# A change to a kernel

A Trainium2 kernel in raw Bass. Each change is traced through the code before it is run; then its result is given, and at the end why.

## The inputs

From the reference program:

~~~python
kernel_name = 'mk_vit_tower_postln_d1_tok_img768_r4_c78f6d'
~~~

The reference program's inputs, by name, type and shape:

~~~text
x: float32 [64, 3, 112, 112]
L0_tok_w0: float32 [12, 3, 3, 3]
L0_tok_s0: float32 [12]
L0_tok_b0: float32 [12]
L0_tok_wdw: float32 [588, 1, 3, 3]
L0_tok_sdw: float32 [588]
L0_tok_bdw: float32 [588]
L0_tok_wpw: float32 [588, 12, 1, 1]
L0_tok_spw: float32 [588]
L0_tok_bpw: float32 [588]
L0_tok_w1: float32 [48, 12, 4, 4]
L0_tok_s1: float32 [48]
L0_tok_b1: float32 [48]
L0_tok_w2: float32 [48, 48, 2, 2]
L0_tok_s2: float32 [48]
L0_tok_b2: float32 [48]
L0_tok_w3: float32 [192, 48, 2, 2]
L0_tok_s3: float32 [192]
L0_tok_b3: float32 [192]
L0_attn_W_qkv: float32 [192, 576]
L0_attn_b_qkv: float32 [576]
L0_attn_W_proj: float32 [192, 192]
L0_attn_b_proj: float32 [192]
L0_attn_W_gp: float32 [192, 49]
L0_attn_alpha: float32 []
L0_ffn_phi: float32 [4, 256, 192]
L0_ffn_w1: float32 [4, 192, 768]
L0_ffn_b1: float32 [4, 768]
L0_ffn_w2: float32 [4, 768, 192]
L0_ffn_b2: float32 [4, 192]
~~~

## The kernel

This version passes the check below. Parts that the changes do not touch are left out, as marked.

~~~python
from contextlib import ExitStack
import numpy as np
import concourse.bass as bass
from concourse import mybir
F32 = mybir.dt.float32
F32R = mybir.dt.float32r
ALU = mybir.AluOpType
ACT = mybir.ActivationFunctionType
AX_X = mybir.AxisListType.X
P = 128
IMAGES, CIN, SIDE = 64, 3, 112
GRID = 7
RS = SIDE // GRID
CH = 12
CB = P // RS
CR = CH - CB
REGIONS = GRID * GRID
HALF = IMAGES // 2
E = 192
EH = E // 2
C2 = 48
TOKENS = GRID * GRID
HALO = RS + 2
KX = CIN * HALO
KLO = 64
KS = KLO + KX
XW = SIDE + 2
GW = RS + 2
LAST_STEP = REGIONS + 1
NREG = HALF * RS
Q = RS // 4
SLOT = 64
TW = 441 + REGIONS + 588 + REGIONS
NP = GRID * CH * GRID
GROUPS = ((0, 4), (4, 7))
def strided_at(step):
    found = [(gy, 0) for gy in range(GRID) if step == GRID * gy + 6]
    return found + [(gy, 1) for gy in range(GRID) if step == min(GRID * gy + 9, LAST_STEP)]
def bank_sets():
    order = []
    for step in range(LAST_STEP + 1):
        if step < REGIONS:
            order.append(("c0", step))
        if 1 <= step <= REGIONS:
            order.append(("dw", step - 1))
        if step >= 2:
            order.append(("pw", step - 2))
        order += [("c1", x) for x in strided_at(step)]
    return {job: 3 * (n % 2) for n, job in enumerate(order)}
O_DW, O_BDW, O_PW, O_BPW = 0, 441, 490, 1078
TURN = (0, 1, 2)
def conv_phase(nc, a, XT, Y1, ident):
    x = a["x"]
    with ExitStack() as ctx:
        def sb(name, shape, dt=F32):
            return ctx.enter_context(nc.sbuf_tensor(name, shape, dt))
        def sem(name):
            return ctx.enter_context(nc.semaphore(name))
        space = Y1[:, :, :].rearrange("p j d -> p (j d)")
        X = sb("X", [KS, 2, HALF, XW])
        XS = sb("XS", [KS, 2, 2, HALF, HALO], F32R)
        XR = (slice(0, KX), slice(KLO, KS))
        G = sb("G", [P, 2, HALF, 3, RS])
        GQ = sb("GQ", [P, GRID + 1, 3 * NREG])
        DQ = sb("DQ", [P, 2, 3 * NREG])
        D0 = sb("D0", [P, 3, NREG])
        D = (D0, space[:, 4480:6016].rearrange("p (t n) -> p t n", t=3))
        H1 = space[:, 0:3584].rearrange("p (q b x) -> p q b x", q=4, b=HALF)
        H2 = space[:, 3584:4480].rearrange("p (h b x) -> p h b x", h=2, b=HALF)
        WD = sb("WD", [P, 2, 3, 3, 32])
        MD = sb("MD", [P, 3, 3, 3, RS])
        W0 = sb("W0", [KS, 2, 3, P], F32R)
        W0B = sb("W0B", [KS, 2, 3, P], F32R)
        WP = sb("WP", [P, 2, 7, 32])
        W1 = sb("W1", [P, 3, 4, 64])
        W2 = sb("W2", [P, 2, 2, 64])
        W3 = sb("W3", [P, 2, 2, 96])
        TAB = sb("TAB", [P, 3, O_BDW])
        TBD = sb("TBD", [P, 3, REGIONS])
        TQ = sb("TQ", [P, 3, NP])
        TQB = sb("TQB", [P, 2, REGIONS])
        mY = sb("mY", [P, 3, HALO])
        mYL = sb("mYL", [P, 3, 3, RS])
        mE = sb("mE", [P, 8, 4])
        mH = sb("mH", [P, 2, 4])
        mL = sb("mL", [P, 4])
        mX = sb("mX", [KS, HALO])
        mC = sb("mC", [P, CB])
        m2 = sb("m2", [P, 2])
        SEL = space[0:C2, 4480:5632].rearrange("p (s n) -> p s n", n=P)
        b0v = sb("b0v", [P, 2])
        b1v = sb("b1v", [P, 1])
        b2v = sb("b2v", [P, 1])
        b3v = sb("b3v", [96, 2])
        raw = space[0:96, 0:3584]
        T12 = raw[0:CH, 1344:1344 + TW]
        s12 = raw[0:CH, 2471:2471 + REGIONS + 588]
        w0s = sb("w0s", [CIN, CH, 9])
        s0s = sb("s0s", [CIN, CH])
        w1s = raw[0:C2, 0:192]
        w2s = raw[0:C2, 192:384]
        w3s = raw[:, 384:768].rearrange("o (h n) -> o h n", h=2)
        s123 = sb("s123", [96, 4])
        b0s = sb("b0s", [CH, 1])
        w1t = raw[0:C2, 3108:3300].rearrange("p (k o) -> p k o", k=4)
        w0c = sb("w0c", [CIN, 9, CH])
        zrow = sb("zrow", [1, SIDE])
        zero_row = sb("zero_row", [P, 1])
        ps = ctx.enter_context(nc.psum_tensor("ps", [P, 8, 512], F32))
        early = GQ[:, :, :].rearrange("p g n -> p (g n)")
        X0, X1 = (early[0:KS, 576 * s:576 * s + 576].rearrange("p (t c y) -> p t c y", t=3, y=RS) for s in range(2))
        mXF = early[0:KS, 2176:2752].rearrange("p (d c y) -> p d c y", d=3, y=RS)
        w2p = early[0:C2, 1152:1664].rearrange("o (y x c) -> o y x c", x=2, y=2)
        w3p = early[0:96, 1664:2176].rearrange("o (h x c) -> o h x c", h=2, x=2)
        CST_MASKS, CST_DONE = 21, 27
        SCALED = 46
        COPIED = SCALED + 1 + 15 + 2 + 2 + 4 + 7
        TRANSPOSED = COPIED + 6
        PREP_DONE = TRANSPOSED + 3
        HALVES = ((0, NP // 2), (NP // 2, NP))
        BANKS = bank_sets()
        x_cleared = sem("x_cleared")
        x_loaded = sem("x_loaded")
        x_hi = sem("x_hi")
        x_split = sem("x_split")
        par = sem("par")
        next_loaded = sem("next_loaded")
        cst = sem("cst")
        prep = sem("prep")
        tr = sem("tr")
        c0_mm = sem("c0_mm")
        c0_act = sem("c0_act")
        wd_ok = sem("wd_ok")
        wp_ok = sem("wp_ok")
        dw_mm = sem("dw_mm")
        dw_act = sem("dw_act")
        pw_mm = sem("pw_mm")
        pw_add = sem("pw_add")
        g3 = sem("g3")
        gx = (sem("gx_even"), sem("gx_odd"))
        dq = (sem("dq_even"), sem("dq_odd"))
        c1_mm = sem("c1_mm")
        c1_half = sem("c1_half")
        c1_act = sem("c1_act")
        c2_mm = sem("c2_mm")
        c2_act = sem("c2_act")
        c3_mm = sem("c3_mm")
        c3_dve = sem("c3_dve")
        chained = sem("chained")
        block = ctx.enter_context(nc.Block())
        NPAR = 24
        def wait(eng, s, n):
            if n > 0:
                eng.wait_ge(s, n)
        def strided_banks(gy, k):
            base = BANKS["c1", (gy, k)]
            return (base, base + 1, base + 2, 6 if base else 7)
        def residual(g, t):
            return GQ[:, g + 1, :].rearrange("p (b t x) -> p t b x", t=3, x=RS)[:, t]
        @block.sync
        def _(sp):
            def image_rows(gy, h, c):
                first, last = gy == 0, gy == GRID - 1
                src = x[h * HALF:(h + 1) * HALF, c]
                p = KLO * h + c * HALO
                dst = X[:, gy % 2, :, 1:1 + SIDE]
                sp.dma_start(dst[p + 1:p + 1 + RS], src[:, RS * gy:RS * gy + RS, :].rearrange("b y x -> y b x")).then_inc(x_loaded, 16)
                if not first:
                    sp.dma_start(dst[p:p + 1], src[:, RS * gy - 1:RS * gy, :].rearrange("b y x -> y b x")).then_inc(x_loaded, 16)
                if not last:
                    sp.dma_start(dst[p + HALO - 1:p + HALO],
                                 src[:, RS * gy + RS:RS * gy + RS + 1, :].rearrange("b y x -> y b x")).then_inc(x_loaded, 16)
                else:
                    sp.dma_start(dst[p + HALO - 1:p + HALO],
                                 zrow[0:1, :].unsqueeze(1).broadcast_to([1, HALF, SIDE])).then_inc(x_loaded, 16)
            sp.wait_ge(x_cleared, 1)
            for h in range(2):
                for c in range(CIN):
                    image_rows(0, h, c)
            for step in range(REGIONS + 1):
                gy, g = step // GRID, step % GRID
                if step < REGIONS:
                    sp.wait_ge(c0_act, 3 * (step + 1))
                    if gy and g < GRID - 1:
                        sp.wait_ge(c1_mm, 2 * (gy - 1) + (1 if g + 1 < GROUPS[0][1] else 2))
                    for q in range(4):
                        sp.dma_start(GQ[32 * q:32 * q + 32, g + 1, :],
                                     G[q:P:4, step % 2, :, :, :].rearrange("p b t x -> p (b t x)")).then_inc(gx[step % 2], 16)
                    if gy < GRID - 1 and g < 6:
                        if g == 0:
                            wait(sp, x_split, GRID * gy)
                            sp.wait_ge(x_cleared, 2)
                        image_rows(gy + 1, g // CIN, g % CIN)
                if step >= 1:
                    r = step - 1
                    sp.wait_ge(dw_act, 3 * (r + 1))
                    wait(sp, pw_mm, 3 * (r - 1))
                    for q in range(4):
                        sp.dma_start(DQ[32 * q:32 * q + 32, r % 2, :],
                                     D[r % 2][q:P:4, :, :].rearrange("p t n -> p (t n)")).then_inc(dq[r % 2], 16)
            sp.wait_ge(dq[1], 64 * (REGIONS // 2))
            load_attention_weights(sp.dma_start, a, Y1, next_loaded)
            sp.wait_ge(next_loaded, 16 * 4)
        @block.scalar
        def _(act):
            def param(dst, src):
                act.dma_start(dst, src, allow_slow_non_contiguous=True).then_inc(par, 16)
            param(w0s[:, :, :], a["w0"].rearrange("o c a b -> c o (a b)"))
            param(s0s[:, :], a["s0"].rearrange("(a o) -> a o", a=1).broadcast_to([CIN, CH]))
            param(T12[:, O_DW:O_BDW].rearrange("c (r t) -> c r t", t=9), a["wdw"].rearrange("(r c) u a b -> c r (u a b)", c=CH))
            param(s12[:, 0:REGIONS], a["sdw"].rearrange("(r c) -> c r", c=CH))
            param(T12[:, O_BDW:O_PW], a["bdw"].rearrange("(r c) -> c r", c=CH))
            param(T12[:, O_BPW:TW], a["bpw"].rearrange("(r c) -> c r", c=CH))
            param(T12[:, O_PW:O_BPW], a["wpw"].rearrange("q c u v -> c (q u v)"))
            param(s12[:, REGIONS:], a["spw"].rearrange("(a q) -> a q", a=1).broadcast_to([CH, 588]))
            param(b0s[:, :], a["b0"].rearrange("(c u) -> c u", u=1))
            param(w1s[:, :], a["w1"].rearrange("o c a b -> o (c a b)"))
            param(w2s[:, :], a["w2"].rearrange("o c a b -> o (c a b)"))
            param(w3s[:, :, :], a["w3"].rearrange("(h o) c a b -> o h (c a b)", h=2))
            param(s123[0:C2, 0:1], a["s1"].rearrange("(c u) -> c u", u=1))
            param(s123[0:C2, 1:2], a["s2"].rearrange("(c u) -> c u", u=1))
            param(s123[:, 2:4], a["s3"].rearrange("(h o) -> o h", h=2))
            param(b3v[:, :], a["b3"].rearrange("(h o) -> o h", h=2))
            for b, name in ((b1v, "b1"), (b2v, "b2")):
                for h in range(2):
                    param(b[64 * h:64 * h + C2, :], a[name].rearrange("(c u) -> c u", u=1))
                    param(b[64 * h + C2:64 * h + 64, :], a[name][0:16].rearrange("(c u) -> c u", u=1))
            act.wait_ge(prep, PREP_DONE)
            def first_gelu(r):
                act.wait_ge(c0_mm, r + 1)
                wait(act, dw_mm, r - 1)
                wait(act, gx[r % 2], 64 * (r // 2))
                for t in range(3):
                    act.activation(G[:, r % 2, :, t, :], ps[:, BANKS["c0", r] + t, :].rearrange("p (b x) -> p b x", x=RS),
                                   ACT.Gelu, bias=b0v[:, t // 2:t // 2 + 1]).then_inc(c0_act, 1)
            def depthwise_gelu(r):
                act.wait_ge(dw_mm, r + 1)
                wait(act, dq[r % 2], 64 * (r // 2))
                for t in range(3):
                    act.activation(D[r % 2][:, t, :], ps[:, BANKS["dw", r] + t, :], ACT.Gelu,
                                   bias=TBD[:, t, r:r + 1]).then_inc(dw_act, 1)
            def last_gelu(r):
                g = r % GRID
                for t in range(3):
                    act.wait_ge(pw_add, 3 * r + t + 1)
                    if g:
                        act.wait_ge(g3, 3 * r)
                    src = residual(g, t).rearrange("p b (x k) -> p k b x", k=4)
                    dst = GQ[:, g, NREG * t:NREG * t + NREG].rearrange("p (k b x) -> p k b x", k=4, b=HALF)
                    act.activation(dst, src, ACT.Gelu).then_inc(g3, 1)
            def strided_gelu(gy, k):
                lo, hi = GROUPS[k]
                act.wait_ge(c1_mm, 2 * gy + k + 1)
                for q in range(4):
                    src = ps[:, strided_banks(gy, k)[q], 0:P * (hi - lo)].rearrange("p (g b x) -> p g b x", g=hi - lo, b=HALF)
                    dst = H1[:, q, :, 4 * lo:4 * hi].rearrange("p b (g x) -> p g b x", g=hi - lo)
                    act.activation(dst, src, ACT.Gelu, bias=b1v[:, 0:1]).then_inc(c1_act, 1)
            def second_gelu(gy):
                for h in range(2):
                    act.wait_ge(c2_mm, gy + 1)
                    act.activation(H2[:, h, :, :], ps[:, 6 + h, 0:448].rearrange("p (b x) -> p b x", b=HALF),
                                   ACT.Gelu, bias=b2v[:, 0:1]).then_inc(c2_act, 1)
            for step in range(LAST_STEP + 1):
                if step < REGIONS:
                    first_gelu(step)
                if step >= 10 and step % GRID == 3:
                    second_gelu(step // GRID - 1)
                if 1 <= step <= REGIONS:
                    depthwise_gelu(step - 1)
                if step >= 2:
                    last_gelu(step - 2)
                for gy, k in strided_at(step):
                    strided_gelu(gy, k)
            second_gelu(GRID - 1)
        @block.gpsimd
        def _(pool):
            n = [0]
            def step(ins):
                n[0] += 1
                ins.then_inc(cst, 1)
                pool.wait_ge(cst, n[0])
            def mark(v, pattern, base, slope):
                step(pool.affine_select(out=v, in_=v, compare_op=ALU.not_equal, fill=1.0, base=base,
                                        pattern=pattern, channel_multiplier=slope))
            pool.memset(zrow[:, :], 0.0)
            pool.memset(X[:, 0, :, :], 0.0).then_inc(x_cleared, 1)
            pool.wait_ge(x_cleared, 1)
            step(pool.memset(ident[:, :], 0.0))
            mark(ident[:, :], [[-1, P]], 0, 1)
            step(pool.memset(mY[:, :, :], 0.0))
            step(pool.memset(SEL[:, :, :], 0.0))
            mark(SEL[0:CH, 0, :].rearrange("c (j y) -> c j y", y=RS), [[-1, CB], [0, RS]], 0, 1)
            mark(SEL[0:CH, 1, :].rearrange("c (h j y) -> c h j y", h=2, y=RS), [[0, 2], [-1, CR], [0, RS]], -CB, 1)
            for lo in (0, KLO):
                mark(SEL[0:CIN, 2, lo:lo + KX].rearrange("c (j y) -> c j y", y=HALO), [[-1, CIN], [0, HALO]], 0, 1)
            mark(SEL[:, 3, :].rearrange("c (q j) -> c q j", q=4), [[0, 4], [-1, 32]], 0, 1)
            for h in range(2):
                mark(SEL[:, 4 + h, :].rearrange("c (q h j) -> c q h j", q=4, h=2)[:, :, h, :], [[0, 4], [-1, 16]], -32, 1)
            mark(SEL[0:CH, 6, :].rearrange("c (q j y) -> c q j y", q=4, y=4), [[0, 4], [-1, 8], [0, 4]], 0, 1)
            v = SEL[0:CH, 7, :].rearrange("c (q j y) -> c q j y", q=4, y=4)
            mark(v[:, :, 2:8, :], [[0, 4], [-1, 6], [0, 4]], 0, 1)
            mark(v[:, :, 0:2, :], [[0, 4], [-1, 2], [0, 4]], -6, 1)
            mark(SEL[0:CH, 8, :].rearrange("c (q j y) -> c q j y", q=8, y=4), [[0, 8], [-1, 4], [0, 4]], -CB, 1)
            step(pool.memset(mC[:, :], 1.0))
            step(pool.affine_select(out=mC[:, :], in_=mC[:, :], compare_op=ALU.is_ge, fill=0.0,
                                    base=0, pattern=[[-RS, CB]], channel_multiplier=1))
            step(pool.affine_select(out=mC[:, :], in_=mC[:, :], compare_op=ALU.is_ge, fill=0.0,
                                    base=RS - 1, pattern=[[RS, CB]], channel_multiplier=-1))
            step(pool.memset(zero_row[:, :], 0.0))
            step(pool.memset(early[:, 1152:2176], 0.0))
            step(pool.memset(W1[:, :, :, :], 0.0))
            assert n[0] == CST_MASKS, n[0]
            step(pool.memset(WP[:, :, :, :], 0.0))
            step(pool.memset(W2[:, :, :, :], 0.0))
            step(pool.memset(W3[:, :, :, :], 0.0))
            step(pool.memset(XT[:, :, :, :], 0.0))
            step(pool.memset(XT[96:97, 1, :, :], 1.0))
            step(pool.nop())
            assert n[0] == CST_DONE, n[0]
            pool.memset(X[:, 1, :, :], 0.0).then_inc(x_cleared, 1)
        @block.vector
        def _(dve):
            n = [0]
            def step(ins, wait=True):
                n[0] += 1
                ins.then_inc(prep, 1)
                if wait:
                    dve.wait_ge(prep, n[0])
            dve.wait_ge(cst, CST_MASKS)
            at_row = ident[:, :].rearrange("p (j l q) -> p q l j", l=4, q=4)
            for t in range(3):
                dst = mY[:, t, 1:1 + RS].rearrange("p (q l) -> p q l", l=4)
                step(dve.tensor_reduce(dst[:, 0:4 - t], at_row[:, t:4], AX_X, ALU.add))
                if t:
                    step(dve.tensor_reduce(dst[:, 4 - t:4], at_row[:, 0:t], AX_X, ALU.add))
            step(dve.tensor_tensor(mX[:, :], ident[0:KS, 0:HALO], ident[0:KS, HALO:2 * HALO], ALU.add))
            for j in (2 * HALO, KLO, KLO + HALO, KLO + 2 * HALO):
                step(dve.tensor_tensor(mX[:, :], mX[:, :], ident[0:KS, j:j + HALO], ALU.add))
            step(dve.tensor_reduce(m2[:, :], mC[:, :].rearrange("p (m j) -> p j m", j=2), AX_X, ALU.add))
            for dy in range(3):
                for t in range(3):
                    step(dve.tensor_copy(mYL[:, t, dy, :].rearrange("p (l q) -> p q l", q=4),
                                         mY[:, t, dy:dy + RS].rearrange("p (q l) -> p q l", l=4)))
                for rows_, lo, n_, t in ((slice(0, KLO), 0, CB, 0), (slice(KLO, KS), 0, CB, 1), (slice(0, KS), CB, CR, 2)):
                    dst = mXF[rows_, dy, lo:lo + n_].rearrange("p c (l q) -> p c q l", q=4)
                    src = mX[rows_, dy:dy + RS].rearrange("p (q l) -> p q l", l=4).unsqueeze(1)
                    k_ = rows_.stop - rows_.start
                    step(dve.tensor_copy(dst[:, :, t:4], src[:, :, 0:4 - t].broadcast_to([k_, n_, 4 - t, 4])))
                    if t:
                        step(dve.tensor_copy(dst[:, :, 0:t], src[:, :, 4 - t:4].broadcast_to([k_, n_, t, 4])))
            step(dve.tensor_reduce(mE[:, :, :], ident[:, :].rearrange("p (e c l) -> p e l c", c=4, l=4), AX_X, ALU.add))
            for h in range(2):
                v = mE[:, :, :].rearrange("p (q h) l -> p h l q", h=2)[:, 1 - h]
                step(dve.tensor_reduce(mH[:, h, :], v, AX_X, ALU.add))
            step(dve.tensor_tensor(mL[:, :], mH[:, 0, :], mH[:, 1, :], ALU.add))
            dve.wait_ge(par, 16 * NPAR)
            v = T12[:, O_DW:O_BDW].rearrange("c (r t) -> c r t", t=9)
            step(dve.tensor_tensor(v, v, s12[:, 0:REGIONS].unsqueeze(2).broadcast_to([CH, REGIONS, 9]), ALU.mult))
            v = T12[:, O_PW:O_BPW]
            step(dve.tensor_tensor(v, v, s12[:, REGIONS:], ALU.mult))
            step(dve.tensor_tensor(w0c[:, :, :], w0s[:, :, :].rearrange("c o t -> c t o"),
                                   s0s[:, :].unsqueeze(1).broadcast_to([CIN, 9, CH]), ALU.mult))
            step(dve.tensor_scalar(w1s[:, :], w1s[:, :], s123[0:C2, 0:1], None, ALU.mult))
            for h in range(2):
                ins = dve.tensor_scalar(w2p[:, :, :, 64 * h:64 * h + C2], w2s[:, :].rearrange("o (c y x) -> o y x c", y=2, x=2),
                                        s123[0:C2, 1:2], None, ALU.mult)
            step(ins)
            for h in range(2):
                for y in range(2):
                    v = w3s[:, h, :].rearrange("o (c y x) -> o y x c", y=2, x=2)[:, y]
                    ins = dve.tensor_scalar(w3p[:, h, :, 64 * y:64 * y + C2], v, s123[:, 2 + h:3 + h], None, ALU.mult)
                step(ins)
            assert n[0] == SCALED, n[0]
            dve.wait_ge(tr, 1)
            step(dve.tensor_copy(b0v[:, :], ps[:, 7, 0:2]), False)
            w0r = ps[0:KS, 6, 0:9 * CH].rearrange("p (y x c) -> p y x c", y=3, x=3)
            for dx in range(3):
                for dy in range(3):
                    m = mXF[:, dy]
                    w = w0r[:, dy, dx, :].unsqueeze(2).broadcast_to([KS, CH, RS])
                    if dy == 0:
                        step(dve.tensor_tensor(X0[:, dx], w, m, ALU.mult))
                    else:
                        step(dve.tensor_tensor(X1[:, dx], w, m, ALU.mult))
                        step(dve.tensor_tensor(X0[:, dx], X0[:, dx], X1[:, dx], ALU.add))
            zeros = zero_row[0:KS, 0:1].unsqueeze(1).broadcast_to([KS, 3, P])
            for part in range(2):
                step(dve.tensor_copy(W0B[:, part, :, :], zeros))
            full = X0.rearrange("p t c y -> p t (c y)")
            step(dve.tensor_copy(W0[:, 0, :, :], full[:, :, 0:P]))
            step(dve.tensor_tensor(W0[:, 1, :, :], full[:, :, 0:P], W0[:, 0, :, :].bitcast(F32), ALU.subtract))
            for h, r in enumerate(XR):
                hi, v = W0B[r, 0, :, 64 * h:64 * h + 64], full[r, :, P:CH * RS]
                step(dve.tensor_copy(hi, v))
                step(dve.tensor_tensor(W0B[r, 1, :, 64 * h:64 * h + 64], v, hi.bitcast(F32), ALU.subtract))
            dve.wait_ge(tr, 2)
            for t in range(3):
                step(dve.tensor_copy(TAB[:, t, :], ps[:, t // 2, 0:O_BDW]), False)
            for t in (0, 2):
                step(dve.tensor_copy(TBD[:, t, :], ps[:, t // 2, O_BDW:O_PW]), False)
            for k in range(2):
                step(dve.tensor_copy(TQ[:, k, :].rearrange("p (s n) -> p s n", s=2), ps[:, 2 + 2 * k:4 + 2 * k, 0:NP // 2]), False)
            dve.wait_ge(cst, CST_DONE)
            assert n[0] == COPIED, n[0]
            dve.wait_ge(tr, 3)
            step(dve.tensor_copy(w1t[:, :, :], ps[0:C2, 0, 0:4 * C2].rearrange("p (k o) -> p k o", k=4)), False)
            step(dve.tensor_copy(W2[:, :, :, 0:C2], ps[:, 1, 0:4 * C2].rearrange("p (y x o) -> p y x o", y=2, x=2)), False)
            step(dve.tensor_copy(W3[:, :, :, :], ps[:, 2, 0:384].rearrange("p (h k o) -> p k h o", k=2, h=2)), False)
            step(dve.tensor_copy(TBD[:, 1, :], ps[:, 5, 0:REGIONS]), False)
            step(dve.tensor_copy(TQ[:, 2, :].rearrange("p (s n) -> p s n", s=2), ps[:, 3:5, 0:NP // 2]), False)
            step(dve.tensor_copy(TQB[:, :, :], ps[:, 5, 64:192].rearrange("p (k n) -> p k n", k=2)[:, :, 0:REGIONS]), False)
            assert n[0] == TRANSPOSED, n[0]
            dve.wait_ge(tr, 4)
            for s in range(3):
                v = ps[:, 6 + (s + 1) // 2, 256 * (s // 2):256 * (s // 2) + 4 * C2].rearrange("p (k o) -> p k o", k=4)
                step(dve.tensor_copy(W1[:, s, :, 0:C2], v), False)
            dve.wait_ge(prep, n[0])
            assert n[0] == PREP_DONE, n[0]
            def split(r):
                gy, g = r // GRID, r % GRID
                if g == 0:
                    dve.wait_ge(x_loaded, 16 * (18 * gy + 12))
                wait(dve, c0_mm, r - 1)
                v = X[:, gy % 2, :, RS * g:RS * g + HALO]
                dve.tensor_copy(XS[:, r % 2, 0], v).then_inc(x_hi, 1)
                dve.wait_ge(x_hi, r + 1)
                dve.tensor_tensor(XS[:, r % 2, 1], v, XS[:, r % 2, 0].bitcast(F32), ALU.subtract).then_inc(x_split, 1)
            def tokens(gy):
                for o in range(2):
                    dve.wait_ge(c3_mm, 2 * gy + o + 1)
                    for h in range(2):
                        dve.tensor_scalar(XT[0:96, o, :, SLOT * h + GRID * gy:SLOT * h + GRID * gy + GRID],
                                          ps[0:96, 6 + o, 224 * h:224 * h + 224].rearrange("p (b x) -> p b x", b=HALF),
                                          b3v[:, o:o + 1], None, ALU.add).then_inc(c3_dve, 1)
            def depthwise_matrices(r):
                wait(dve, wd_ok, r)
                wait(dve, dw_mm, r - 1)
                for dy in range(3):
                    at = 9 * r + 3 * dy
                    ins = dve.tensor_tensor(MD[:, dy], TAB[:, :, at:at + 3].unsqueeze(3).broadcast_to([P, 3, 3, RS]),
                                            mYL[:, :, dy, :].unsqueeze(2).broadcast_to([P, 3, 3, RS]), ALU.mult)
                ins.then_inc(chained, 1)
                dve.wait_ge(chained, 3 * r + 1)
                for dy in (1, 2):
                    dve.tensor_tensor(MD[:, 0], MD[:, 0], MD[:, dy], ALU.add).then_inc(chained, 1)
                    dve.wait_ge(chained, 3 * r + 1 + dy)
                for t in range(3):
                    ins = dve.tensor_tensor(WD[:, r % 2, t].rearrange("p x (c y) -> p x c y", y=RS),
                                            MD[:, 0, t].unsqueeze(2).broadcast_to([P, 3, 2, RS]),
                                            m2[:, :].unsqueeze(1).unsqueeze(3).broadcast_to([P, 3, 2, RS]), ALU.mult)
                ins.then_inc(wd_ok, 1)
            def pointwise_matrices(r):
                s = r % 2
                wait(dve, pw_mm, 3 * (r - 1))
                natural, turned, both = (TQ[:, k, CH * r:CH * r + CH] for k in range(3))
                def block(i, rows_, lo, n_):
                    w = WP[:, s, i, :].rearrange("p (c y) -> p c y", y=4)[:, lo:lo + n_]
                    return dve.tensor_tensor(w, rows_.unsqueeze(2).broadcast_to([P, n_, 4]),
                                             mL[:, :].unsqueeze(1).broadcast_to([P, n_, 4]), ALU.mult)
                block(0, natural[:, 0:CB], 0, CB)
                block(1, turned[:, 0:CB], 0, CB)
                dve.tensor_tensor(WP[:, s, 2:4, :].rearrange("p h (c y) -> p h c y", y=4),
                                  both[:, 0:CB].unsqueeze(1).unsqueeze(3).broadcast_to([P, 2, CB, 4]),
                                  mH[:, :, :].unsqueeze(2).broadcast_to([P, 2, CB, 4]), ALU.mult)
                block(4, natural[:, CB:CH], 0, CR)
                block(5, turned[:, CB:CH], CR, CR)
                dve.tensor_tensor(WP[:, s, 6, :].rearrange("p (h c y) -> p h c y", h=2, y=4),
                                  both[:, CB:CH].unsqueeze(1).unsqueeze(3).broadcast_to([P, 2, CR, 4]),
                                  mH[:, :, :].unsqueeze(2).broadcast_to([P, 2, CR, 4]), ALU.mult).then_inc(wp_ok, 1)
            def add(r):
                dve.wait_ge(gx[r % 2], 64 * (r // 2 + 1))
                for t in range(3):
                    dve.wait_ge(pw_mm, 3 * r + t + 1)
                    v = residual(r % GRID, t)
                    dve.scalar_tensor_tensor(out=v, in0=ps[:, BANKS["pw", r] + t, :].rearrange("p (b x) -> p b x", x=RS),
                                             scalar=TQB[:, t // 2, r:r + 1], in1=v, op0=ALU.add, op1=ALU.add).then_inc(pw_add, 1)
            split(0)
            for step in range(LAST_STEP + 1):
# ... lines 479 to 484 left out
                if step >= 2:
                    add(step - 2)
                if step >= 11 and step % GRID == 4:
                    tokens(step // GRID - 1)
            tokens(GRID - 1)
        @block.tensor
        def _(pe):
# ... lines 492 to 523 left out
            def first_conv(r):
                base = BANKS["c0", r]
                pe.wait_ge(x_split, r + 1)
                if r < 3:
                    wait(pe, c0_act, 3 * r)
                if strided_at(r - 1):
                    pe.wait_ge(pw_add, 3 * (r - 2))
# ... lines 531 to 539 left out
            def depthwise(r):
                base = BANKS["dw", r]
                pe.wait_ge(wd_ok, r + 1)
                pe.wait_ge(c0_act, 3 * (r + 1))
                if r == 1:
                    pe.wait_ge(dw_act, 3)
# ... lines 546 to 558 left out
            def pointwise(r):
                base = BANKS["pw", r]
                pe.wait_ge(wp_ok, r + 1)
                pe.wait_ge(c0_act, 3 * min(r + 3, REGIONS))
                if r == REGIONS - 2:
                    pe.wait_ge(c1_act, 8 * GRID - 4)
# ... lines 565 to 567 left out
                def blocks(src, to, w, start, stop):
                    for q in range(4):
                        m, of = slice(32 * q, 32 * q + 32), 32 * ((q + to) % 4)
                        ins = mm(ps[of:of + 32, base + to, :], WP[m, r % 2, w, :], DQ[m, r % 2, NREG * src:NREG * src + NREG],
                                 start=start, stop=stop)
                    return ins
# ... lines 574 to 580 left out
            def strided_conv(gy, k):
                lo, hi = GROUPS[k]
                wait(pe, c3_dve, 4 * gy)
                pe.wait_ge(dw_act, 3 * min(GRID * gy + (6, 9)[k], REGIONS))
                pe.wait_ge(g3, 3 * (gy * GRID + hi))
                def part(kx, rest, start, stop):
                    for q in range(4):
                        for h in range(2):
                            m = 32 * ((q + (2 if rest else h)) % 4)
                            at = NREG * (2 if rest else h) + P * kx
                            w = W1[m:m + 32, 1 + h if rest else 0, kx, :]
                            ins = mm(ps[64 * h:64 * h + 64, strided_banks(gy, k)[q], 0:P * (hi - lo)], w, GQ[m:m + 32, lo:hi, at:at + P],
                                     start=start, stop=stop)
                    return ins
# ... lines 595 to 598 left out
                for kx in range(4):
                    ins = part(kx, 1, False, kx == 3)
                ins.then_inc(c1_mm, 1)
            def second_conv(gy):
                pe.wait_ge(c1_act, 8 * (gy + 1))
                for y in range(2):
                    for kx in range(2):
                        for t in range(2):
                            for h in range(2):
                                rows = slice(64 * h, 64 * h + 64)
                                ins = mm(ps[64 * t:64 * t + 64, 6 + h, 0:448], W2[rows, y, kx, :], H1[rows, 2 * t + y, :, kx:28:2],
                                         start=(y + kx == 0), stop=(y + kx == 2))
                ins.then_inc(c2_mm, 1)
            def third_conv(gy):
                pe.wait_ge(c2_act, 2 * (gy + 1))
                for o in range(2):
                    for h in range(2):
                        for kx in range(2):
                            ins = mm(ps[0:96, 6 + o, 224 * h:224 * h + 224], W3[:, kx, o, :], H2[:, h, :, kx:14:2],
                                     start=(kx == 0), stop=(kx == 1))
                    ins.then_inc(c3_mm, 1)
            for step in range(LAST_STEP + 1):
                if step < REGIONS:
                    first_conv(step)
                if step >= 10 and step % GRID == 3:
                    second_conv(step // GRID - 1)
                if step >= 11 and step % GRID == 4:
                    third_conv(step // GRID - 1)
                if 1 <= step <= REGIONS:
# ... lines 628 to 634 left out
def attention_weights(Y1):
    space = Y1[:, :, :].rearrange("p j d -> p (j d)")
    lo = HALF * E - 6 * E - 2 * TOKENS - 2 * E
    WQ = space[0:EH + 1, lo:lo + 6 * E].rearrange("p (h n) -> p h n", h=2)
    WGP = space[0:EH, lo + 6 * E:lo + 6 * E + 2 * TOKENS].rearrange("p (h n) -> p h n", h=2)
    WPJ = space[0:EH, lo + 6 * E + 2 * TOKENS:HALF * E].rearrange("p (h n) -> p h n", h=2)
    return WQ, WGP, WPJ
def load_attention_weights(dma, a, Y1, done):
    WQ, WGP, WPJ = attention_weights(Y1)
    dma(WQ[0:EH, :, :], a["wqkv"].rearrange("(h k) n -> k h n", h=2)).then_inc(done, 16)
    dma(WQ[EH:EH + 1, 1, :], a["bqkv"].rearrange("(u n) -> u n", u=1)).then_inc(done, 16)
    dma(WGP[:, :, :], a["wgp"].rearrange("(h k) n -> k h n", h=2)).then_inc(done, 16)
    dma(WPJ[:, :, :], a["wproj"].rearrange("(h k) n -> k h n", h=2)).then_inc(done, 16)
def attention_phase(nc, a, XT, Y1, ident):
    PAIRS = HALF
    GP = 4
    STEPS = PAIRS // GP
    KG = 49
    EA = EH + 1
    HK = ((slice(0, EH), 0), (slice(0, EA), 1))
    with ExitStack() as ctx:
        def sb(name, shape, dt=F32):
            return ctx.enter_context(nc.sbuf_tensor(name, shape, dt))
        def sem(name):
            return ctx.enter_context(nc.semaphore(name))
        WQ, WGP, WPJ = attention_weights(Y1)
        WQT = sb("WQT", [EH, 3, 2, E + 1])
        GM = sb("GM", [EA, 2, E + 1])
        WR = sb("WR", [EA, 2, KG + 2 * E])
        XP = sb("XP", [EA, 2, GP, P])
        UT = sb("UT", [EA, 2, GP, P])
        VP = sb("VP", [P, PAIRS, 2 * E])
        SC = sb("SC", [P, PAIRS, KG])
        GA = sb("GA", [P, PAIRS, KG])
        GG = sb("GG", [P, PAIRS, KG])
        GT = sb("GT", [P, GP, P])
# ... lines 671 to 673 left out
        BD = sb("BD", [P, GP, P])
        BT = sb("BT", [P, GP, P])
# ... lines 676 to 681 left out
        ps = ctx.enter_context(nc.psum_tensor("psa", [P, 8, 512], F32))
# ... lines 683 to 708 left out
        BY_DVE = 27
        def normalized(eng, j):
            return eng.tensor_scalar(Y1[:, j, :], Y1[:, j, :], mv[:, j, 0:1], mv[:, j, 1:2], ALU.subtract, ALU.mult)
        @block.sync
        def _(sp):
            def param(dst, src):
                sp.dma_start(dst, src).then_inc(par, 16)
            param(WR[EH:EA, 1, KG + E:], a["bproj"].rearrange("(u n) -> u n", u=1))
            param(al[:, 0:1], a["alpha"].rearrange("(u n) -> u n", u=1).broadcast_to([P, 1]))
# ... lines 718 to 848 left out
            def step(ins):
                done[0] += 1
                ins.then_inc(soft, 1)
                dve.wait_ge(soft, done[0])
            def wide(v):
                return v[:, :].unsqueeze(2).broadcast_to([P, PAIRS, KG])
# ... lines 855 to 862 left out
            def group_copy(g):
                dve.wait_ge(gt_mm, g + 1)
                at = bass.ds(g * GP, GP) if not isinstance(g, int) else slice(GP * g, GP * g + GP)
                dve.tensor_copy(BD[:, :, 0:KG], GA[:, at, :]).then_inc(bd, 1)
            def group_step(g, last):
                dve.wait_ge(gg_mm, g + 1)
                dve.wait_ge(gt_mm, g + 2)
                dve.tensor_copy(GT[:, :, :], ps[:, 0, :].rearrange("p (k n) -> p k n", k=GP)).then_inc(gt_cp, 1)
                if not last:
                    group_copy(g + 1)
                dve.wait_ge(gg_mm, g + 2)
                at = bass.ds(g * GP, GP) if not isinstance(g, int) else slice(GP * g, GP * g + GP)
                dve.tensor_copy(GG[:, at, :], ps[:, 1, 0:GP * KG].rearrange("p (k n) -> p k n", k=GP)).then_inc(gg_cp, 1)
# ... lines 876 to 894 left out
            def weights_copy(g):
                dve.wait_ge(bt_mm, g + 1)
                at = bass.ds(g * GP, GP) if not isinstance(g, int) else slice(GP * g, GP * g + GP)
                for i in range(2):
                    r = slice(SLOT * i, SLOT * i + SLOT)
                    ins = dve.tensor_copy(BD[r, :, SLOT * i:SLOT * i + KG], SC[r, at, :])
                ins.then_inc(bd, 1)
# ... lines 902 to 933 left out
EXPERTS, HID = 4, 768
SLOTS = 256
NS = EXPERTS * SLOTS
SCH = NS // P
HH = HID // 2
STAGES = 2 * EXPERTS
ROTATING = 2
JOBS = ("y", "l", "t", "w", "cd", "zt")
IN_TURN = ("l", "t", "w", "cd", "zt")
def pair_items():
    items = [(item, at - STAGES) for item, at in (
        (("y", 0), 0.5), (("y", 1), 1.5), (("l", 0), 2.5), (("l", 1), 3.5),
        (("t", 0), 3.55), (("t", 1), 4.65), (("expt",), 5.25), (("expc",), 5.26), (("dt",), 6.15))]
    for s in range(STAGES):
        items += [(("h", s), s), (("z", s), s + 1.1), (("ze", s), s + 1.1), (("w", s), s - 1.8),
                  (("w2", s), s + 2.3), (("zt", s), s + 1.4)]
    items += [(("cd", e), 2 * e - (1.4 if e else 0.85)) for e in range(EXPERTS)]
    return items + [(("sum", 0), 6.97), (("sum", 1), 7.97), (("sum", 2), STAGES + 0.95),
                    (("out",), STAGES + 1.97), (("norm",), STAGES + 2.97)]
ORDER = ("h", "z", "ze", "w", "w2", "out", "zt", "y", "l", "cd", "t", "expt", "expc", "dt", "sum", "norm")
def ffn_stage(pairs):
    found = []
    for r in pairs:
        for item, at in pair_items():
            t = round(at + STAGES * r, 3)
            if 0 <= t < STAGES:
                found.append((t, ORDER.index(item[0]), item, r))
    return [(r, item) for _, _, item, r in sorted(found)]
def jobs_of(pairs):
    jobs = [x for x in ffn_stage(pairs) if x[1][0] in JOBS]
    return {x: n for n, x in enumerate(jobs)}
JOBS_BEFORE_0 = len(jobs_of((1,)))
JOBS_BEFORE_1 = JOBS_BEFORE_0 + len(jobs_of((0, 1)))
STAGE_JOBS = len(jobs_of((-1, 0, 1)))
def turns_of(pairs):
    return [x for x in jobs_of(pairs) if x[1][0] in IN_TURN]
# ... lines 970 to 972 left out
class Stage:
    def __init__(self, j, parity, pairs):
        self.j, self.parity = j, parity
        self.pairs, self.events, self.jobs = pairs, ffn_stage(pairs), jobs_of(pairs)
        self.fixed = isinstance(j, int) and j < 1
        self.before = jobs_of(((1,) if j == 0 else ()) if self.fixed else (-1, 0, 1))
        if self.fixed:
            self.first = JOBS_BEFORE_0 if j == 0 else 0
            self.turn = TURNS_BEFORE_0 if j == 0 else 0
        else:
            last = pairs == (-1,)
            self.first = JOBS_BEFORE_1 - (JOBS_BEFORE_0 if last else 0)
            self.turn = TURNS_BEFORE_1 - (TURNS_BEFORE_0 if last else 0)
    def times(self, r, per, more):
        if isinstance(self.j, int):
            v = (self.j + r) * per + more
            return v if v > 0 else None
        assert (1 + r) * per + more > 0
        return self.j * per + (r * per + more)
    def job(self, n):
        if self.fixed:
            return self.first + n if self.first + n > 0 else None
        return self.times(-1, STAGE_JOBS, self.first + n)
    def bank(self, r, ev):
        return (self.turn + turns_of(self.pairs).index((r, ev))) % ROTATING
    def free(self, r, ev):
        turns = turns_of(self.pairs)
        n = turns.index((r, ev))
        if n >= ROTATING:
            return self.job(self.jobs[turns[n - ROTATING]] + 1)
        before = list(self.before)
        if not before:
            return None
        earlier = [i for i, x in enumerate(before) if x[1][0] in IN_TURN][n - ROTATING]
        return self.job(earlier + 1 - len(before))
    def ready(self, r, *items):
        done = [self.jobs[r, i] + 1 for i in items if (r, i) in self.jobs]
        done += [self.before[r + 1, i] + 1 - len(self.before) for i in items
                 if (r, i) not in self.jobs and (r + 1, i) in self.before]
        return self.job(max(done)) if done else None
def ffn_phase(nc, a, Y1, ident, out):
    PAIRS = HALF
    KT = TOKENS
    LOW, HIGH = slice(0, SLOT), slice(SLOT, P)
    KE = EH + 1
    TERMS = ((P, 0, 0), (P, 0, 1), (P, 1, 0), (P, 2, 2), (KE, 3, 3))
    IMG = (slice(0, SLOT), slice(SLOT, P))
    with ExitStack() as ctx:
        def sb(name, shape, dt=F32):
            return ctx.enter_context(nc.sbuf_tensor(name, shape, dt))
        def sem(name):
            return ctx.enter_context(nc.semaphore(name))
        PT = sb("PT", [P, 4, NS], F32R)
# ... lines 1026 to 1028 left out
        YP = sb("YP", [P, 2, 2 * P])
        YT = sb("YT", [P, 2, 4, P], F32R)
        PH = sb("PH", [P, SCH, 2 * P])
        FB = sb("FB", [P, EXPERTS * HID])
        LS = sb("LS", [P, NS])
        C = sb("C", [P, 2, NS])
        CS = sb("CS", [P, 2, EXPERTS])
        LT = sb("LT", [P, SCH, 2, KT])
        DT = sb("DT", [P, SCH, 2, SLOT])
        CT = sb("CT", [P, 2, 2, P])
        D = sb("FD", [P, 2, 2, SLOTS], F32R)
        R = sb("R", [P, 2, 2, HID], F32R)
        HF = sb("HF", [P, 4, 2, HH])
        ZS = sb("ZS", [P, 2, HH])
        ZT = sb("ZT", [P, 2, 3, P])
# ... lines 1044 to 1058 left out
        def stage(h, e):
            return spaces[EXPERTS * h + e]
        ps = ctx.enter_context(nc.psum_tensor("psf", [P, 8, 512], F32))
        HB, ZB, OB, MB = 0, 4, 5, 6
        def bank(g, r, ev):
            return ps[:, MB + g.bank(r, ev), :] if ev[0] in IN_TURN else ps[:, ZB, HH:512]
# ... lines 1065 to 1095 left out
        LINKS, OLINKS, O_READ, CS_READ = 5, 10, 8, 7
        NPAR = 3 * EXPERTS + 2
        PREPARED = 10
        def stages(eng, body):
            body(Stage(-1, 1, (1,)))
            body(Stage(0, 0, (0, 1)))
            with eng.Fori(0, PAIRS // 2 - 1) as i:
                for s in range(2):
                    body(Stage(i * 2 + (1 + s), (1 + s) % 2, (-1, 0, 1)))
            body(Stage(PAIRS - 1, 1, (-1, 0)))
            body(Stage(PAIRS, 0, (-1,)))
        def wait(eng, s, value):
            if value is not None:
                eng.wait_ge(s, value)
        @block.sync
        def _(sp):
            def param(dst, src, loaded=par):
                sp.dma_start(dst, src).then_inc(loaded, 16)
            for lo, to in ((0, 0), (P, P), (P, P + SLOT)):
                n = P if to == 0 else SLOT
                param(PH[:, :, to:to + n], a["phi"].rearrange("e (k p) d -> p (e k) d", p=P)[:, :, lo:lo + n], par_phi)
            for e in range(EXPERTS):
                param(stage(0, e), a["fw1"][e, 0:P, :])
                for rows in (LOW, HIGH):
                    param(stage(1, e)[rows], a["fw1"][e, P:E, :])
            sp.wait_ge(zero, 1)
            for row in (SLOT, EH):
                param(FB[row:row + 1, :], a["fb1"].rearrange("(u e) n -> u (e n)", u=1))
            param(W2[:, :, :], a["fw2"].rearrange("e (k p) d -> p (e k) d", p=P), par_last)
            param(B2[:, :, :], a["fb2"].rearrange("(u e) n -> u e n", u=1).broadcast_to([P, EXPERTS, E]), par_last)
            sp.nop().then_inc(stored, 1)
            with sp.Fori(0, PAIRS // 2) as i:
                for s in range(2):
                    sp.wait_ge(o_ok, i * 2 + (s + 1))
                    for h in range(2):
                        sp.dma_start(out[bass.ds(i * 2 + (s + HALF * h), 1), :, :].rearrange("b n d -> (b n) d"),
                                     o[SLOT * h:SLOT * h + KT, s, :]).then_inc(o_st, 16)
                    sp.wait_ge(o_st, i * 64 + (32 * s + 32))
                    sp.nop().then_inc(stored, 1)
            sp.wait_ge(o_st, 32 * PAIRS)
        @block.gpsimd
        def _(pool):
# ... lines 1138 to 1169 left out
        def _(pe):
# ... lines 1171 to 1178 left out
            def body(g):
                for r, ev in g.events:
# ... lines 1181 to 1210 left out
                    if kind == "w2":
# ... lines 1212 to 1216 left out
                        for x in range(3):
                            ins = mm(ps[:, OB, 0:E], ZT[:, i % 2, x, :], W2[:, 3 * i + x, :],
                                     start=(i + x == 0), stop=(i == STAGES - 1 and x == 2))
                        ins.then_inc(w_mm, 1)
                    if kind == "y":
# ... lines 1222 to 1292 left out
        def _(dve):
# ... lines 1294 to 1319 left out
            def body(g):
                for r, ev in g.events:
                    kind, i = ev[0], ev[1] if len(ev) > 1 else None
                    s = (g.parity + r) % 2
                    def step(n, ins):
                        ins.then_inc(link, 1)
                        wait(dve, link, g.times(r, LINKS, n))
                    def ostep(n, ins):
                        ins.then_inc(olink, 1)
                        wait(dve, olink, g.times(r, OLINKS, n))
# ... lines 1330 to 1364 left out
                    if kind == "dt":
                        wait(dve, lt_ex, g.times(r, 1, 1))
                        step(4, dve.tensor_reduce(mt[:, :].rearrange("p (c i) -> p c i", i=2), LT[:, :, :, :], AX_X, ALU.add))
                        step(5, dve.reciprocal(mi[:, :], mt[:, :]))
                    if g.fixed and ev == ("ze", EXPERTS):
                        dve.wait_ge(par_last, 16 * 2)
                    if kind == "ze":
                        wait(dve, z_mm, g.times(r, STAGES, i + 1))
                        dve.tensor_copy(ZS[:, i % 2, :], ps[:, ZB, 0:HH]).then_inc(z_cp, 1)
                    if kind == "zt":
                        wait(dve, w_mm, g.times(r, STAGES, i - 1))
                        dve.tensor_copy(ZT[:, i % 2, :, :], b[:, 0:3 * P].rearrange("p (x n) -> p x n", n=P)).then_inc(m_cp, 1)
                    if kind == "sum" and i == 0:
                        wait(dve, c_ex, g.times(r, 1, 1))
                        ostep(1, dve.tensor_reduce(CS[:, s, :], C[:, s, :].rearrange("p (e n) -> p e n", e=EXPERTS), AX_X, ALU.add))
                    if kind == "sum" and i == 1:
                        ostep(2, dve.tensor_reduce(ss[:, 0:1], CS[:, s, :], AX_X, ALU.add))
                        ostep(3, dve.reciprocal(ss[:, 1:2], ss[:, 0:1]))
                        ostep(4, dve.tensor_scalar(acc[:, :], B2[:, 0, :], CS[:, s, 0:1], None, ALU.mult))
                    if kind == "sum" and i:
                        for e in ((1,), (2, 3))[i - 1]:
                            ostep(4 + e, dve.scalar_tensor_tensor(out=acc[:, :], in0=B2[:, e, :], scalar=CS[:, s, e:e + 1],
# ... lines 1387 to 1402 left out
def tower(nc, a, out):
    with ExitStack() as ctx:
        ident = ctx.enter_context(nc.sbuf_tensor("ident", [P, P], F32))
        Y1 = ctx.enter_context(nc.sbuf_tensor("Y1", [P, HALF, E], F32))
        with ExitStack() as tokens:
            XT = tokens.enter_context(nc.sbuf_tensor("XT", [EH + 1, 2, HALF, P], F32))
            conv_phase(nc, a, XT, Y1, ident)
            attention_phase(nc, a, XT, Y1, ident)
        ffn_phase(nc, a, Y1, ident, out)
_NAMES = {"x": "x", "wqkv": "L0_attn_W_qkv", "bqkv": "L0_attn_b_qkv", "wproj": "L0_attn_W_proj",
# ... lines 1413 to 1416 left out
def kernel(**inputs):
# ... lines 1418 to 1421 left out
    for short, name in _NAMES.items():
# ... lines 1423 to 1426 left out
        a[short] = nc.dram_tensor(f"in_{short}", v.shape, mybir.dt.from_np(v.dtype), kind="ExternalInput").ap()
    out = nc.dram_tensor("out_tokens", (IMAGES, TOKENS, E), F32, kind="ExternalOutput").ap()
# ... lines 1429 to 1432 left out
~~~

## The check

Each version is built for the chip and then run in the instruction-level simulator with its race detector on. The run must end, and the outputs must be finite and agree with the reference within bounds. A version can fail by a data race, a semaphore race, a deadlock, NaN or inf, wrong values, a read of memory that it has not written, or a refusal by the build. The simulator fills memory that was never written with NaN and refuses most reads of bytes that still belong to an earlier tile.

## Change 1, to the kernel above

~~~diff
--- before.py
+++ after.py
@@ -180,12 +180,6 @@
             for step in range(REGIONS + 1):
                 gy, g = step // GRID, step % GRID
                 if step < REGIONS:
-                    sp.wait_ge(c0_act, 3 * (step + 1))
-                    if gy and g < GRID - 1:
-                        sp.wait_ge(c1_mm, 2 * (gy - 1) + (1 if g + 1 < GROUPS[0][1] else 2))
-                    for q in range(4):
-                        sp.dma_start(GQ[32 * q:32 * q + 32, g + 1, :],
-                                     G[q:P:4, step % 2, :, :, :].rearrange("p b t x -> p (b t x)")).then_inc(gx[step % 2], 16)
                     if gy < GRID - 1 and g < 6:
                         if g == 0:
                             wait(sp, x_split, GRID * gy)
@@ -260,6 +254,14 @@
                     act.wait_ge(c2_mm, gy + 1)
                     act.activation(H2[:, h, :, :], ps[:, 6 + h, 0:448].rearrange("p (b x) -> p b x", b=HALF),
                                    ACT.Gelu, bias=b2v[:, 0:1]).then_inc(c2_act, 1)
+            def move_residual(r):
+                gy, g = r // GRID, r % GRID
+                act.wait_ge(c0_act, 3 * (r + 1))
+                if gy and g < GRID - 1:
+                    act.wait_ge(c1_mm, 2 * (gy - 1) + (1 if g + 1 < GROUPS[0][1] else 2))
+                for q in range(4):
+                    act.dma_start(GQ[32 * q:32 * q + 32, g + 1, :],
+                                  G[q:P:4, r % 2, :, :, :].rearrange("p b t x -> p (b t x)")).then_inc(gx[r % 2], 16)
             for step in range(LAST_STEP + 1):
                 if step < REGIONS:
                     first_gelu(step)
@@ -267,6 +269,8 @@
                     second_gelu(step // GRID - 1)
                 if 1 <= step <= REGIONS:
                     depthwise_gelu(step - 1)
+                if step < REGIONS:
+                    move_residual(step)
                 if step >= 2:
                     last_gelu(step - 2)
                 for gy, k in strided_at(step):
~~~

### Trace

1. The diff, in order.
 - SP loop: the wait `sp.wait_ge(c0_act, 3 * (step + 1))`, the `c1_mm` wait and four G→GQ DMAs (inc `gx`) go. The `image_rows` code for `X` and `x_loaded` stays and now opens each step.
 - ACT: new `move_residual(r)` with both waits and the four DMAs.
 - ACT loop: `move_residual(step)` is called after `depthwise_gelu(step - 1)` and before `last_gelu(step - 2)`.

2. Operand legality of the moved DMAs. They copy F32 from SBUF to SBUF with no cast, issued from ACT, which the Trainium skill counts as a hardware descriptor queue like SP. The shapes are the old ones, [32, 3072/2 = 1536] on both sides, and the region index is passed as `r`. This place is legal.

3. Is G complete when the DMA reads it? `act.wait_ge(c0_act, 3 * (r + 1))` stands in front: r=0 needs 3, r=24 needs 75, r=48 needs 147. `first_gelu(r)` gives three increments on completion. The reuse of G is held by `wait(act, gx[r % 2], 64 * (r // 2))`: r=2 needs 64 on the even semaphore, which is exactly the four DMAs of r=0. So two sets never share one `gx` in flight, and `add(r)` with `64 * (r // 2 + 1)` has one meaning only.

4. Do GQ rows get overwritten too early? Row g+1 at gy≥1: for g=0..2 the wait is 2gy-1, the `strided_conv(gy-1, 0)` that reads rows 0..3; for g=3..5 it is 2gy, the reader of rows 4..6. Row 7 (g=6) has no `c1_mm` wait. Its last reader is `last_gelu(r - 7)`, issued at ACT step r-5. ACT is strict FIFO, and the `c0_act` wait shows that the later `first_gelu(r)` has completed. For r=0, row 1 overlaps `early`; ACT passed `act.wait_ge(prep, PREP_DONE)` first. Rows hold.

5. Can ACT block itself? At ACT step 7gy the wait asks for the conv of PE step 7gy-1. That conv needs `dw_act` 3(7gy-1), given at ACT step 7gy-1, and `g3` 3(7gy-3), given by `last_gelu(7gy-4)` at ACT step 7gy-2. With gy=1: `dw_act` 18 from step 6, `g3` 12 from step 5. At ACT step 7gy+3 it asks for 2gy, the conv of PE step 7gy+2, which needs `g3` 21gy from ACT step 7gy+1 and `dw_act` 3(7gy+2) from ACT step 7gy+2. `c3_dve` 4(gy-1) comes from `tokens(gy-2)` at DVE step 7gy-3. The printed waits leave no cycle; the PE loop tail is left out and is not guessed at.

6. What did the removed SP wait order besides G? On SP, what remains before `image_rows(gy + 1, 0, 0)` at step 7gy is `wait(sp, x_split, GRID * gy)` and `sp.wait_ge(x_cleared, 2)`, plus the previous step's `dw_act` wait. Overwrite of `X[:, (gy+1)%2]`: its readers are the splits of row gy-1, and `x_split` ≥ 7gy covers regions up to 7gy-1. At gy=0 the buffer was cleared, held by `x_cleared` 2. The contents of X are not overwritten early.

7. Is the count on `x_loaded` still unambiguous? Row 0 issues 6 calls of 2 DMAs, 12·16 = 192. Each later row gives 18·16 = 288. `split(r)` at g==0 runs `dve.wait_ge(x_loaded, 16 * (18 * gy + 12))`: 192, 480, 768, and so on. That threshold stands for row gy only if no DMA of row gy+1 is in flight before it is met.
 - Before the change, at step 0: SP waited for `c0_act` ≥ 3, which follows `first_gelu(0)`, `c0_mm` 1, `x_split` 1, and hence the `x_loaded` ≥ 192 wait. Row 1 could start only after the wait for row 0.
 - After: SP issues the 12 row-0 DMAs, enters step 0, waits only for `x_cleared` 2 from Pool (which never looks at `x_loaded`), and issues `image_rows(1, 0, 0)`. That is 3 more DMAs with 48 further increments on the same semaphore.

8. Could queue order rescue it? The DMAs share the SP queue, but the skill's page on DMA bandwidth and descriptors says that completion is not FIFO per issuing engine, and that two DMAs in flight on one semaphore let the later one's early completions fill the earlier one's count. Fifteen DMAs can thus give 192 with a row-0 load unfinished: the main loads of 16 partitions and the 1-partition halo rows use different engine counts, and the engines finish independently. The wait in `split(0)` can be met by row-1 increments, and `dve.tensor_copy(XS[:, 0, 0], v)` would then read X while it is being written.

9. Middle trip, gy=3, step 21. The last SP wait before it is `dw_act` ≥ 60 from step 20 (region 19), which ACT gives at its step 20. `x_split` ≥ 21 says that regions 0..20 are split; all belong to rows 0..2. The row-3 loads were issued at steps 14..19, and nothing on SP shows the last of them, those of step 19, landed; the wait for 16·66 = 1056 belongs to `split(21)`. Row 4's first 3 DMAs may be in flight beside them. The gap closes at g=1: step 21's DQ part waits for `dw_act` ≥ 63, which ACT gives after `first_gelu(21)`. So only the g=0 call is loose, in each row from gy=0 to gy=5. gy=6 issues no loads.

10. Timing side. Pool has about 27 constant steps before the second `x_cleared` increment, so row 0 may well have landed in a given run. That is a duration, not an order. A detector that goes by ordering finds the increments unordered with the DVE wait.

11. Remaining places. DQ copies keep `dw_act` and `pw_mm`; `load_attention_weights` keeps `dq[1]` ≥ 1536 = 64·24, which is the odd regions' full count. Neither relied on the removed wait.

12. Weighing. The moved DMAs are properly guarded. The first fault is the shared count of `x_loaded`: met at step 0 between row-1 increments and the `x_loaded` ≥ 192 wait of `split(0)`, and repeated each row. It should be reported as a semaphore race, with the data race on X as its consequence; correct values in a lucky run remain possible, but the ordering is absent on every schedule.

Verdict before the run: it fails with a semaphore race (chance of passing: 14 in 100).

### Result

The version failed with a semaphore race.

~~~text
SemaphoreRace: DVE (I-2094) waits for semaphore $101 x_loaded >= 192, which can be met by SP (I-53) (incremented it to 16), SP (I-54) (incremented it to 32), SP (I-55) (incremented it to 48), SP (I-56) (incremented it to 64), SP (I-57) (incremented it to 80), SP (I-58) (incremented it to 96), SP (I-59) (incremented it to 112), SP (I-60) (incremented it to 128), SP (I-61) (incremented it to 144), SP (I-62) (incremented it to 160), SP (I-63) (incremented it to 176), SP (I-64) (incremented it to 192) and also by SP (I-59) (incremented it to 112), SP (I-60) (incremented it to 128), SP (I-61) (incremented it to 144), SP (I-62) (incremented it to 160), SP (I-63) (incremented it to 176), SP (I-64) (incremented it to 192), SP (I-66) (incremented it to 208), SP (I-67) (incremented it to 224), SP (I-68) (incremented it to 240), SP (I-69) (incremented it to 256), SP (I-70) (incremented it to 272), 
~~~

## Trying a fix

Steps 7 to 9 found it: the DVE wait `x_loaded >= 192` in `split(0)` counts row-0 loads SP I-53 to I-64, while row-1 loads from I-66 on can fill it. SP must stay behind `split(GRID * gy)`; `x_split` at `GRID * gy + 1` supplies that at every `g == 0`.

~~~diff
--- before.py
+++ after.py
@@ -183,5 +183,5 @@
                     if gy < GRID - 1 and g < 6:
                         if g == 0:
-                            wait(sp, x_split, GRID * gy)
+                            sp.wait_ge(x_split, GRID * gy + 1)
                             sp.wait_ge(x_cleared, 2)
                         image_rows(gy + 1, g // CIN, g % CIN)
~~~

The increment awaited on `x_split` comes from `split(7 * gy)`, after its `x_loaded` wait, so each next row's increments follow that wait: 1, 8, up to 36 on `x_split`. The removed `c0_act` wait implied the same split, so SP is held no later than in the passing kernel. The moved DMAs could still hide a fault or a cycle through the omitted loop tails, but the printed waits show none. Chance of passing: 90 in 100.

The patched version passed the check.

The run confirms that ordering SP behind the split closes the reported race and that no further fault shows in the check; the patched version was not run on a chip. It is a cure and keeps the whole move to ACT. It gives up overlap of the next row's first loads with unfinished loads of the current row. "SP must stay behind" is too strong: alternating two `x_loaded` semaphores by row parity would also serve.

## Why change 1 failed

The Trainium skill's DMA page gives the deciding rule: with two DMAs in flight on one semaphore, the later one's increments can meet a wait before the earlier has landed. Stale reads were observed on trn2. The removed `c0_act` wait kept SP behind `split(7 * gy)`, and so behind its threshold. On a chip `split` could therefore read unfinished rows of `X`; this is not run.

The trace in hindsight. Step 7 decided it, and it holds.

Step 9 is false in "only the g=0 call is loose, in each row from gy=0": at gy=0 the g=1 call is loose too, since step 0 has no DQ part and step 1 issues `image_rows` before its own. Six row-1 DMAs are therefore loose at the start, so with the twelve of row 0 up to eighteen DMAs can raise the count that `split(0)` reads.

Step 8 is also false in "use different engine counts": by the DMA page's rule, slowest dims of 16 and 32 both give k = 16. Independent completion still holds.

Step 9 also errs in "The last SP wait before it is `dw_act` ≥ 60": step 20 then executes `wait(sp, pw_mm, 3 * (r - 1))`, which is 54. Step 6 leaves the same wait out of its list of what remains on SP. That wait says nothing about row 3's loads of step 19, so the finding stands.

Step 5 left the PE loop tail open; the patched version keeps `move_residual` and ran to its end, which settles that for the simulator.

To carry over. When DMAs move to another queue, list what each wait that leaves with them ordered for the DMAs that stay. Where those share one counting semaphore, check that no later batch can start before the earlier batch's threshold has been met.
